# A change to a kernel

A Trainium2 kernel in raw Bass. Each change is traced through the code before it is run; then its result is given, and at the end why.

## The inputs

From the reference program:

~~~python
kernel_name = 'mk_seq_postln_d2_jaxref_r4_7f2bab'
~~~

The reference program's inputs, by name, type and shape:

~~~text
L0_attn_x: float32 [4, 1024, 256]
L0_attn_w_qkv: float32 [768, 256]
L0_attn_w_out: float32 [256, 256]
L0_ffn_W_r: float32 [256, 256]
L0_ffn_W_k: float32 [256, 256]
L0_ffn_W_v: float32 [256, 256]
L0_ffn_mu_r: float32 [256]
L0_ffn_mu_k: float32 [256]
L1_attn_Wq: float32 [256, 256]
L1_attn_bq: float32 [256]
L1_attn_Wk: float32 [256, 256]
L1_attn_bk: float32 [256]
L1_attn_Wv: float32 [256, 256]
L1_attn_bv: float32 [256]
L1_attn_Wo: float32 [256, 256]
L1_attn_bo: float32 [256]
L1_attn_random_features: float32 [16, 64]
L1_ffn_ln1_g: float32 [256]
L1_ffn_ln1_b: float32 [256]
L1_ffn_Wqkv: float32 [256, 768]
L1_ffn_Wproj: float32 [256, 256]
L1_ffn_ln2_g: float32 [256]
L1_ffn_ln2_b: float32 [256]
L1_ffn_Wgate: float32 [256, 8]
L1_ffn_W1: float32 [8, 256, 1024]
L1_ffn_b1: float32 [8, 1024]
L1_ffn_W2: float32 [8, 1024, 256]
L1_ffn_b2: float32 [8, 256]
~~~

## The kernel

This version passes the check below. Parts that the changes do not touch are left out, as marked.

~~~python
from collections import namedtuple
from contextlib import ExitStack
import numpy as np
import concourse.bass as bass
from concourse import mybir
ALU = mybir.AluOpType
ACT = mybir.ActivationFunctionType
AX = mybir.AxisListType
F32 = mybir.dt.float32
BF16 = mybir.dt.bfloat16
U32 = mybir.dt.uint32
P = 128
B, T, D = 4, 1024, 256
NT = T // P
NC = D // P
H, HD = 16, 16
HG = 4
NG = H // HG
WINDOW = 64
HALF = HD // 2
SCALE = HD ** -0.5
SLOTS = 6
KS = SLOTS * HD
KM = KS + 3
RING = 3
RING_COLUMNS = 1536
WQ = P + WINDOW
E_, F_, TOPK = 8, 1024, 2
N = B * T
CAP = 2 * N // E_
NF = F_ // P
CT = CAP // P
NEG = -2.0 ** 100
EPS = 1e-5
LEAST_IDLE = 1.0
FILLED = 0.6
# ... lines 37 to 42 stand in the diff
BANK = 512
DROPPED = 65536.0
TWO_ONES = float(np.array([0x3F803F80], np.uint32).view(np.float32)[0])
def named(things):
    return namedtuple("Named", list(things))(*things.values())
def semaphores(nc, ctx, prefix, names):
    made = {n: ctx.enter_context(nc.semaphore(f"{prefix}_{n}")) for n in names.split()}
    return named(dict(made, all=[h for n, h in made.items() if not n.endswith("_gathered")]))
def dve_chain(dve, sem):
    count = [0]
    def link(ins):
        count[0] += 1
        ins.then_inc(sem, 1)
        dve.wait_ge(sem, count[0])
    return link
Step = namedtuple("Step", "engine cost after")
class Planner:
    LATE = {"PE": 0.2, "DVE": 0.14, "ACT": 0.14, "POOL": 0.1}
    LANDING = {"load": 4.5, "spread": 2.2, "source": 4.0, "x3_in": 3.0, "x3_out": 3.0, "x4_out": 3.0, "put": 2.5, "zeros": 6.0, "expert": 8.0, "later": 5.0}
    def takes(self, x):
        return x[0] in self.TAKEN_BY and (x[0] != "values" or x[-1] == 0)
    def left_by(self, x):
        return (self.TAKEN_BY[x[0]],) + (x[1:-1] if x[0] == "values" else x[1:])
    def begin(self):
        self.steps, self.kinds = {}, {}
    def add(self, x, engine, cost, *after):
        mine = self.kinds.setdefault(x[0], [])
        self.steps[x] = Step(engine, cost, [y for y in after if y is not None] + mine[-1:])
        mine.append(x)
    def arrange(self):
        steps = self.steps
        order = {x: n for k in self.kinds.values() for n, x in enumerate(k)}
        followers = {x: [] for x in steps}
        for x, st in steps.items():
            for y in st.after:
                followers[y].append(x)
        waiting = {x: len(followers[x]) for x in steps}
        urgent, ends = {}, [x for x in steps if not followers[x]]
        while ends:
            x = ends.pop()
            st = steps[x]
            urgent[x] = st.cost + max([urgent[y] + (0.0 if steps[y].engine == st.engine else self.LANDING[x[0]]
                                                    if x[0] in self.LANDING else self.LATE[st.engine])
                                       for y in followers[x]], default=self.AHEAD.get((x[0], x[-1]), 0.0))
            for y in st.after:
                waiting[y] -= 1
                if not waiting[y]:
                    ends.append(y)
        queues = {}
        for kind, xs in self.kinds.items():
            queues.setdefault(steps[xs[0]].engine, []).append([list(reversed(xs))])
        free_at, done, banks, bank_free = {}, {}, {}, {b: 0.0 for b in self.BANKS}
        self.program = {e: [] for e in ("PE", "DVE", "ACT", "POOL", "SP")}
        self.bank, self.after, used = {}, {}, {}
        self.idle = {}
        issue_of = {self.left_by(x): x for k in self.TAKEN_BY for x in self.kinds.get(k, []) if self.takes(x)}
        now, left = 0.0, len(steps)
        while left:
            soonest, moved = None, False
            for engine, lists in queues.items():
                at = free_at.get(engine, 0.0)
                best, at = None, free_at.get(engine, 0.0)
                for (q,) in lists:
                    if not q:
                        continue
                    x = q[-1]
                    if any(y not in done for y in steps[x].after):
                        continue
                    ready = max([done[y] + (0.0 if steps[y].engine == engine else self.LANDING[y[0]] if y[0] in self.LANDING
                                            else self.LATE[steps[y].engine]) for y in steps[x].after], default=0.0)
                    if self.takes(x):
                        b = min(bank_free, key=lambda k: bank_free[k])
                        ready = max(ready, bank_free[b])
                    start = max(at, ready)
                    if start > now:
                        soonest = start if soonest is None else min(soonest, start)
                    elif best is None or urgent[x] > urgent[best[0]]:
                        best = (x, q)
                if best is not None:
                    x, q = best
# ... lines 123 to 136 left out
            if not moved:
                assert soonest is not None
                now = soonest
        self.order = order
# ... lines 141 to 155 left out
class Plan(Planner):
# ... lines 157 to 163 left out
    def __init__(self, order):
        self.batch, self.windowed = [b for b, w in order], [w for b, w in order]
        self.groups = len(order)
        self.units = [(g, h) for g in range(self.groups) for h in range(2)]
        self.of_kind = {x: [g for g in range(self.groups) if order[g] == x] for x in dict.fromkeys(order)}
# ... lines 169 to 175 left out
        self.add(("expert",), "SP", 1.5, ("power",) + self.last_piece(self.groups - 2, 1))
# ... lines 177 to 188 left out
    def count_shared(self):
        for xs in self.program.values():
            told = {}
            for x in xs:
                if x[0] in LAYER_KINDS:
                    name = SIGNAL.get(x[0], x[0])
                    self.order[x] = told.get(name, 0)
                    told[name] = self.order[x] + 1
    def query_cells(self, g, h):
        w = self.windowed[g]
        return [(t, max(P * t, BANK * h), min(BANK * (h + 1), P * t + WQ if w else T))
                for t in range(NT) if max(P * t, BANK * h) < min(BANK * (h + 1), P * t + WQ if w else T)]
    def key_spans(self, g, t):
        if self.windowed[g]:
            return [(max(0, P * t - WINDOW), P * t + P)]
        e = P * t + P
        return [(0, e)] if e <= BANK else [(0, BANK), (BANK, e)]
    def pieces(self, g, a, e):
        n = 2 if self.windowed[g] else 4 if e - a <= P else 2 if e - a <= 2 * P else 1
        return [(tuple(range(k, k + n)), a, e) for k in range(0, HG, n)]
    def final_values(self, g, h):
        return ("values",) + self.batch_of[g, h, self.query_cells(g, h)[-1][0]]
    def place_cells(self):
        self.batches, self.batch_of, self.column, self.freed_by = {}, {}, {}, {}
        at, held = 0, []
        for g, h in self.units:
            cells = self.query_cells(g, h)
            sizes = (3, 2) if len(cells) == 5 else (2,) * (len(cells) // 2)
            ends = [sum(sizes[:n + 1]) for n in range(len(sizes))]
            for n, end in enumerate(ends):
                self.batches[g, h, n] = cells[end - sizes[n]:end]
                for t, a, e in self.batches[g, h, n]:
                    if at + e - a > RING_COLUMNS:
                        at = 0
                    over = [x for x, y, z in held if y < at + e - a and z > at]
                    held = [x for x in held if x[0] not in over]
                    self.column[g, h, t], self.batch_of[g, h, t] = at, (g, h, n)
                    self.freed_by[g, h, t] = self.batch_of[over[-1]] if over else None
                    held.append(((g, h, t), at, at + e - a))
                    at += e - a
    def describe(self):
        groups, windowed, add = self.groups, self.windowed, self.add
        units = self.units
        def before(u, n):
            i = units.index(u) - n
            return units[i] if i >= 0 else None
        def name(kind, *at):
            x = (kind,) + at
            return x if x in self.steps else None
        turned, i = [], 0
        self.place_cells()
        for b in range(1, B):
            add(("source", b), "SP", 6.0, ("h_turn", 1, NC - 1, b - 1))
            for y in range(2):
                for c in range(NC):
                    add(("fetch", y, c, b), "PE", 0.435, *[] if b == EARLY else [("source", b), ("out1", 3, b - 1)])
                    add(("refill", y, c, b), "ACT", 0.52, ("fetch", y, c, b))
        def prep(j):
            b = self.batch[2 * j]
            rows = (("refill", 1, NC - 1, b) if b else None) if windowed[2 * j] else ("h_take", 1, NC - 1, b)
            for t in range(NT):
                n = NT * j + t
                add(("proj", j, t), "PE", 1.29, rows,
                    name("load", 2 * j - 1, 1, 5, None) if t == 0 else None,
                    self.final_values(2 * j - 3, 1) if j >= 2 else None)
                add(("rotate", j, t), "DVE", 0.6, ("proj", j, t), name("add", *divmod(n - 2, NT)) if n >= 2 else None)
                add(("store", j, t), "ACT", 0.2, ("rotate", j, t), self.final_values(2 * j - 3, 1) if j >= 2 else None)
                add(("add", j, t), "POOL", 0.88, ("rotate", j, t), name("turn", *divmod(n // 2 - 1, 4)) if n >= 2 else None)
                if t % 2:
                    q = t // 2
                    m = 4 * j + q
                    add(("turn", j, q), "PE", 0.435, ("add", j, t))
                    add(("high", j, q), "ACT", 0.52, ("turn", j, q), *[name("load", g, a, 5, None if g else 1)
                                                                      for g in (2 * j - 2, 2 * j - 1) if j for a in range(2)])
                    add(("rest", j, q), "DVE", 0.6, ("high", j, q), name("low", *divmod(m - 2, 4)) if m >= 2 else None)
                    add(("mid", j, q), "ACT", 0.55, ("rest", j, q))
                    add(("low", j, q), "POOL", 1.2, ("mid", j, q))
                if j == 0 and t % 4 == 3:
                    load(0, t // 4)
            for g in (2 * j, 2 * j + 1):
                if g:
                    load(g)
        def load(g, y=None):
            last = ("power",) + self.last_piece(g - RING, 1) if g >= RING else None
            q = 3 if y is None else 2 * y + 1
# ... lines 274 to 280 stand in the diff
                for a, e in self.key_spans(g, t):
                    for x in self.pieces(g, a, e):
                        mask = x[2] == P * t + P
                        n, w = len(x[0]), e - a
                        y = (("load", 0, 1, 2, t // 4) if g == 0 else ("load", g, 1, 2, None))
                        z = (("load", 0, 0, 5, t // 4) if g == 0 else ("load", g, 0, 5, None))
                        add(("max", g, t, x), "PE", n * (0.003 + (w + (w if windowed[g] else P if mask else 0)) * 0.000417), y, z)
                        add(("reduce", g, t, x), "DVE", 0.06 + n * w * 0.00104, ("max", g, t, x),
                            name("parts", g - 1, h))
            last = name("reduce", g, 4 * h + 3, self.pieces(g, *self.key_spans(g, 4 * h + 3)[-1])[-1])
            if h and not windowed[g]:
                add(("least", g, h), "DVE", 0.1, last)
                last = ("least", g, h)
            add(("parts", g, h), "POOL", 1.6, last,
                name("rows", *before(mine, 2)) if before(mine, 2) else None)
            add(("rows", g, h), "PE", 0.23, ("parts", g, h))
            add(("lines", g, h), "ACT", 0.52, ("rows", g, h), name("spread", *before(mine, 2)) if before(mine, 2) else None)
            add(("spread", g, h), "SP", 0.5, ("lines", g, h))
        def softmax(g, h):
            mine = (g, h)
            cells = self.query_cells(g, h)
            for t, a, e in cells:
                freed = self.freed_by[g, h, t]
                for x in self.pieces(g, a, e):
                    n, w = len(x[0]), e - a
                    add(("exp", g, h, t, x), "PE", n * (0.003 + w * 0.000417), ("spread", g, h), ("values",) + freed if freed else None)
                    add(("power", g, h, t, x), "ACT", 0.09 + n * w * 0.00083, ("exp", g, h, t, x),
                        ("values",) + freed if freed else None)
                edges = self.edges((g, h, t), a, e)
                if edges:
                    add(("clear", g, h, t), "POOL", 0.1 + sum(0.14 + (z - y) * HG * 0.001 for y, z, ahead in edges),
                        ("power", g, h, t, x))
                b = self.batch_of[g, h, t]
                if t == self.batches[b][-1][0]:
                    add(("values",) + b, "PE", 0.24 + sum(e - a for t, a, e in self.batches[b]) * 0.00167,
                        *[("clear", g, h, t) if self.edges((g, h, t), a, e) else ("power", g, h, t, self.pieces(g, a, e)[-1])
                          for t, a, e in self.batches[b]], name("collect", g - 1, h), ("store", g // 2, NT - 1))
            add(("collect", g, h), "ACT", 0.53, ("values",) + b, name("out", g - 1, h))
            add(("out", g, h), "PE", 0.435, ("collect", g, h),
                *([] if self.place_of(g) else [self.known("x4_out", self.batch[g] - 2)] if windowed[g] else
                  [("o_turn", 1, EARLY), ("back", self.group_of(EARLY, True, 0), 1)] if not self.batch[g] else
                  [self.known(*x, self.batch[g] - 1) for x in (("put", TOPK - 1, NT - 1), ("z_turn", 1, 1), ("x4", 3))]))
            add(("divide", g, h), "DVE", 0.7, ("out", g, h))
            if windowed[g] and self.place_of(g) == 1:
                add(("back", g - 1, h), "PE", 0.435, ("divide", g, h), self.xa_left(self.batch[g]))
                add(("keep", g - 1, h), "ACT", 0.52, ("back", g - 1, h))
        for i in range(len(LATER)):
            add(("later", i), "SP", 0.5, ("load", 0, 1, 2, 1))
        for i in range(ZERO_PIECES):
            add(("zeros", i), "SP", 0.5, ("later", len(LATER) - 1), ("divide", 1 + i // 4, i // 2 % 2))
        prep(0)
        prep(1)
        for n in range(groups + 1):
            for h in range(2):
                if n < groups:
                    unit(n, h)
                if n:
                    softmax(n - 1, h)
            if n and n % 2 == 0 and n + 2 < groups:
                prep(n // 2 + 1)
    def known(self, *x):
        return x if 0 <= x[-1] < B else None
    def describe_norm(self, b, name, after, applied):
        for h in range(2):
            self.add((name + "_var", h, b), "DVE", 0.65, (after, 2 * h + 1, b))
            self.add((name + "_root", h, b), "ACT", 0.4, (name + "_var", h, b))
            self.add((name + "_scale", h, b), "DVE", 1.1, (name + "_root", h, b))
            for out in applied:
                for t in range(4 * h, 4 * h + 2):
                    read = ((("x3_act", t, b), ("x3_dve", t + 2, b)) if out == "h" else
                            (("x4", 2 * h + 1, b),) * 2 if out == "z" else (None, None))
                    self.add((out + "_act", t, b), "ACT", 0.51, (name + "_scale", h, b), read[0])
                    self.add((out + "_dve", t + 2, b), "DVE", 0.35, (name + "_scale", h, b), read[1])
    def parts_of(self, b):
        return [range(NT)] if not self.halved(b) else [range(4), range(4, NT)]
    def part_with(self, b, t):
        return [t in tiles for tiles in self.parts_of(b)].index(True)
    def halved(self, b):
        return HALVED and b == B - 1
    def describe_route(self, b):
        add = self.add
        add(("x3_in", b), "SP", 3.0, ("x3_out", b), self.known("out1", 3, b + 1), self.known("x4_out", b - 1))
# ... lines 363 to 371 left out
        add(("x4_out", b), "SP", 0.5, ("x4", 3, b))
# ... lines 373 to 396 left out
    def describe_layer(self, b):
        def add(x, engine, cost, *after, other=()):
            self.add(x + (b,), engine, cost, *[y + (b,) if y and y[0] in LAYER_KINDS else y for y in after], *other)
# ... lines 400 to 465 left out
        add(("x3_out",), "SP", 0.5, ("x3_act", 5), ("x3_dve", 7))
# ... lines 467 to 479 left out
    def wait_bank(self, pe, x, s):
        y = self.after[x]
        if y is not None and y[0] not in LAYER_KINDS:
            x = self.left_by(y)
            pe.wait_ge({"proj": s.pj_read, "fetch": s.fetched, "max": s.max_read, "rows": s.rows_read, "turn": s.rest_done, "values": s.o_read, "exp": s.exp_done,
                        "out": s.out_read, "back": s.back_read}[y[0]], self.order[x] + 1)
        elif y is not None:
            self.done(pe, s, *self.left_by(y))
    def done(self, eng, s, *x):
        eng.wait_ge(s._asdict()[SIGNAL.get(x[0], x[0])], self.order[x] + 1)
# ... lines 490 to 515 left out
def attend_and_pass_on(nc, u, s, moe, sources, cleared, x_dram, w1_dram, w2_dram, b1_dram, b2_dram, first_weights, angles_in, later, early_in, slots_gathered, rows_put, slots_dram, z_slots, x4_dram):
    plan = Plan(ORDER)
    groups, order, windowed = plan.groups, plan.order, plan.windowed
    loaded = [h for n, h in s._asdict().items() if n.startswith("load")]
    rows_sent = (s.m_rows0, s.m_rows1)
    def o_of(g):
        return u.o if windowed[g] and plan.batch[g] != EARLY else u.y
    def in_bank(x, heads, w):
        n = len(heads)
        return u.psum[:, plan.bank[x], :].rearrange("p (h w) -> p h w", h=n)[:, :, 0:w]
    def rows_bank(x):
        return u.psum[:, plan.bank[x], :].bitcast(BF16)[:, 0:BANK]
    def split_of(q, part):
        return u.split[:, :, part, 2 * P * q:2 * P * q + 2 * P]
    def sums_of(g, h):
        return u.psum[:, plan.bank["values", g, h, 0], :]
    def turned_bank(j, q):
        return u.psum[:, plan.bank["turn", j, q], :].rearrange("p (a x) -> p a x", a=2)
    def probs_of(cell, a, e, y=None, z=None):
        at = plan.column[cell]
        return u.probs[:, :, at + (y or a) - a:at + (z or e) - a]
    def last_reduce(g, h):
        return ("reduce", g, 4 * h + 3, plan.pieces(g, *plan.key_spans(g, 4 * h + 3)[-1])[-1])
    def unit_number(g, h):
        return 2 * g + h
    def load_done(eng, g, y=None):
        if g:
            eng.wait_ge(loaded[g % RING], 16 * 2 * SLOTS * (g // RING + (g % RING > 0)))
        else:
            for n in range(2) if y is None else (y,):
                eng.wait_ge(loaded[RING + n], 16 * 2 * SLOTS)
    def done(eng, b, *x):
        plan.done(eng, s, *x, b)
    def bank_of(*x):
        return u.psum[:, plan.bank[x], :]
    def part_of(b, r):
        tiles = plan.parts_of(b)[r]
        return slice(tiles[0], tiles[-1] + 1)
    def routed_bank(kind, r, b):
        return u.psum[:, plan.bank[kind, r, b], 0:NT * E_].rearrange("p (t e) -> p t e", e=E_)
    def bank_pair(*x):
        return bank_of(*x).rearrange("p (t d) -> p t d", t=2)
    def half(h):
        return slice(BANK * h, BANK * h + BANK)
    def four(h):
        return slice(4 * h, 4 * h + 4)
    def product(pe, out, lhs, rhs, k):
        for t in range(2):
            for c in range(NC):
                ins = pe.matmul(out[:, D * t:D * t + D], lhs[:, c, P * (2 * k + t):P * (2 * k + t + 1)], rhs[:, c, :],
                                start=(c == 0), stop=(c == NC - 1))
        return ins
    def turned(pe, out, src, h, c):
        for t in range(4):
            ins = pe.transpose(out[:, P * t:P * t + P], src[:, 4 * h + t, P * c:P * c + P], u.id32[:, :])
        return ins
    def by_features(pe, out, weights, x, h, c):
        for a in range(NC):
            ins = pe.matmul(out, weights[:, a, P * c:P * c + P], x[:, a, half(h)], start=(a == 0), stop=(a == NC - 1))
        return ins
    norm_of = {"z": 1, "n1": 0, "n2": 0, "n3": 0}
    stats_of = {"z": "oc_y", "n1": "y1", "n2": "stats2", "n3": "y3"}
    which = {"z": ("z", 0), "x1": ("n1", 0), "x2": ("n2", 0), "x3": ("n3", 0), "h": ("n3", 1)}
    places = {"z": (u.y, u.y), "x1": (u.src, u.src), "x2": (u.src, u.src), "x3": (u.src, u.x3), "h": (u.src, u.src)}
    def norm_step(x):
        return x[0].split("_")[0], x[1]
    def both(name):
        return 2 if name == "n3" else 1
    sem = s._asdict()
    xa = u.xa[:, :, 1:T + 1]
    with nc.Block(no_gpsimd_drain=True) as block:
        @block.sync
        def _(sp):
            for x in plan.program["SP"]:
                kind = x[0]
                b = x[-1]
                if kind == "source":
                    done(sp, b - 1, "h_turn", 1, NC - 1)
                    sp.dma_start(u.src[:, :, :], x_dram[b:b + 1, :, :].rearrange("o (t p) d -> p (o t) d", p=P)).then_inc(s.src_in, 16)
                elif kind == "load":
                    _, g, a, slot, y = x
                    part = [slot in slots for slots in SLOTS_OF[a]].index(True)
# ... lines 598 to 603 stand in the diff
                                 ).then_inc(loaded[g % RING if g else RING + y], 16)
                elif kind == "spread":
                    _, g, h = x
                    n = unit_number(g, h)
                    sp.wait_ge(s.rows_read, n + 1)
                    sp.dma_start(u.qk[g % RING][KS:KS + 3, 0:HG, BANK * h:BANK * h + BANK], u.mrow[n % 2][0:3 * HG, :]
                                 ).then_inc(rows_sent[n % 2], 16)
                elif kind == "x3_in":
                    sp.wait_ge(s.x3_out, 16 * (b + 1))
                    if b + 1 < B:
                        done(sp, b + 1, "out1", 3)
                    if b:
                        sp.wait_ge(s.x4_out, 16 * b)
                    sp.dma_start(u.o[:, :, :], x4_dram[T * b:T * b + T, :].rearrange("(t p) d -> p t d", p=P)
                                 ).then_inc(s.x3_in, 16)
                elif kind == "x3_out":
                    done(sp, b, "x3_act", 5)
                    done(sp, b, "x3_dve", 7)
                    sp.dma_start(x4_dram[T * b:T * b + T, :].rearrange("(t p) d -> p t d", p=P), u.x3[:, :, :]
                                 ).then_inc(s.x3_out, 16)
                elif kind == "expert":
                    sp.wait_ge(s.exp_done, order[("power",) + plan.last_piece(groups - 2, 1)] + 1)
                    load_expert(sp, 0, u, moe, w1_dram, w2_dram)
                    load_biases(sp, u, moe, b1_dram, b2_dram)
                elif kind == "later":
                    load_later(sp, LATER[b], u, sources, cleared, later, slots_dram, x4_dram)
                elif kind == "zeros":
                    if not b:
                        sp.wait_ge(later, LATER_COUNT)
                    piece = E_ * CAP // ZERO_PIECES
                    sp.dma_start(z_slots[piece * b:piece * (b + 1), :].rearrange("(n p) d -> p n d", p=P),
                                 x4_dram[N:N + P, :].unsqueeze(1).broadcast_to([P, piece // P, D])).then_inc(s.zeros, 16)
                else:
                    done(sp, b, "x4", 3)
                    sp.dma_start(x4_dram[T * b:T * b + T, :].rearrange("(t p) d -> p t d", p=P), u.o[:, :, :]
                                 ).then_inc(s.x4_out, 16)
            for n in range(2):
                sp.wait_ge(rows_sent[n], 16 * groups)
            for out in s.x3_out, s.x4_out:
                sp.wait_ge(out, 16 * B)
        @block.tensor
        def _(pe):
            for x in plan.program["PE"]:
                kind = x[0]
                if x in plan.bank:
                    plan.wait_bank(pe, x, s)
                    for n in range(int(FILLED * plan.idle[x] / FILLER) if plan.idle[x] > LEAST_IDLE else 0):
                        pe.matmul(u.psum[:, plan.bank[x], 0:P], u.id16[:, :], u.id16[:, :], start=True, stop=True,
                                  skip_group_check=True)
                if kind in LAYER_KINDS:
                    out = bank_of(*x)
                    x, b = x[:-1], x[-1]
                    if kind == "oc_turn":
                        pe.wait_ge(s.out_read, order[("divide", plan.group_of(b, False, 2 * x[2] + 1), x[1])] + 1)
                        ins = turned(pe, out, u.y, *x[1:])
                    elif kind == "oc_pj":
                        done(pe, b, "oc_take", x[1] // 2, 1)
                        ins = product(pe, out, u.xtr, u.wproj, x[1])
                    elif kind == "z_turn":
                        done(pe, b, "z_act", 4 * x[1] + 1)
                        done(pe, b, "z_dve", 4 * x[1] + 3)
                        ins = turned(pe, out, u.y, *x[1:])
                    elif kind == "logits":
                        tiles = plan.parts_of(b)[x[1]]
                        done(pe, b, "z_take", tiles[-1] // 4, 1)
                        n = P * len(tiles) // 2
                        for side in range(2):
                            for c in range(NC):
                                k = NC * side + c
                                ins = pe.matmul(out[32 * k:32 * k + 32, 0:n], u.wgate[:, c, :],
                                                u.xtr[:, c, P * tiles[0] + n * side:P * tiles[0] + n * side + n],
                                                start=True, stop=True, tile_position=(0, 32 * k), skip_group_check=True)
                    elif kind == "choose":
                        done(pe, b, "logit_take", x[1])
                        tiles = plan.parts_of(b)[x[1]]
                        n = len(tiles) // 2
                        for i, t in enumerate(tiles):
                            at = P * (tiles[0] + i % n)
                            ins = pe.matmul(out[:, E_ * t:E_ * t + E_], u.xtr[:, 0, at:at + P], u.pairs[:, i // n, :],
                                            start=True, stop=True)
# ... lines 684 to 692 left out
                    elif kind == "o_turn":
                        pe.wait_ge(s.out_read, order[("divide", plan.group_of(b, True, NG - 1), x[1])] + 1)
                        ins = turned(pe, out, u.y if b == EARLY else u.o, x[1], 1)
                    elif kind == "pj":
                        done(pe, b, "o_take", x[1] // 2)
                        pe.wait_ge(s.back_read, order[("keep", plan.group_of(b, True, 0), x[1] // 2)] + 1)
# ... lines 699 to 754 left out
                n = order[x]
                q = u.qk[g % RING]
# ... lines 757 to 791 left out
                elif kind == "max":
# ... lines 793 to 795 left out
                    last = e == P * t + P
# ... lines 797 to 799 left out
                    elif last:
# ... lines 801 to 803 left out
                    for i, h in enumerate(heads):
                        ins = pe.matmul(out[:, i, :], q[0:KS, h, P * t:P * t + P], q[0:KS, HG + h, a:e],
                                        start=not last, stop=True, skip_group_check=True)
# ... lines 807 to 820 left out
                elif kind == "values":
# ... lines 822 to 824 left out
                    for t, a, e in plan.batches[x[1:]]:
                        cell = (g, h2, t)
                        if plan.edges(cell, a, e):
                            pe.wait_ge(s.cleared, order[("clear",) + cell] + 1)
                        else:
                            pe.wait_ge(s.exp_done, order[("power",) + cell + (plan.pieces(g, a, e)[-1],)] + 1)
# ... lines 831 to 842 left out
                elif kind == "back":
                    y = x[2]
                    pe.wait_ge(s.out_read, order[("divide", g + 1, y)] + 1)
# ... lines 846 to 852 left out
        def _(act):
            link = dve_chain(act, s.act_link)
            def take(b, x, turn, out, gain=None, offset=None):
                _, h, c = x
                done(act, b, turn, h, c)
                if gain is None:
                    return act.activation(out, bank_of(turn, h, c, b), ACT.Copy)
                return act.activation(out, bank_of(turn, h, c, b), ACT.Identity, scale=gain[:, c:c + 1], bias=offset[:, c:c + 1])
            for x in plan.program["ACT"]:
# ... lines 862 to 944 left out
                n = order[x]
                if kind == "power":
# ... lines 947 to 950 left out
                    if freed and heads[0] == 0:
                        act.wait_ge(s.pv_done, order[("values",) + freed] + 1)
                    act.activation(probs_of((g, h2, t), a, e)[:, heads[0]:heads[-1] + 1, :], bank, ACT.Exp,
                                   scale=SCALE).then_inc(s.exp_done, 1)
                elif kind == "store":
                    act.wait_ge(s.product_done, n + 1)
                    if g >= 2:
                        act.wait_ge(s.pv_done, order[plan.final_values(2 * g - 3, 1)] + 1)
# ... lines 959 to 977 left out
                elif kind == "collect":
                    h2 = x[2]
                    act.wait_ge(s.pv_done, order[plan.final_values(g, h2)] + 1)
                    if g:
                        act.wait_ge(s.out_ready, order[("out", g - 1, h2)] + 1)
# ... lines 983 to 1001 left out
        def _(dve):
# ... lines 1003 to 1010 left out
            for x in plan.program["DVE"]:
# ... lines 1012 to 1185 left out
                n = order[x]
# ... lines 1187 to 1213 left out
                elif kind == "least":
                    dve.wait_ge(s.max_read, order[last_reduce(g, 1)] + 1)
                    m = u.mneg[:, :, 4:8]
                    dve.tensor_tensor(m, m, u.mhalf[:, :, :], ALU.min).then_inc(s.least_done, 1)
                elif kind == "divide":
# ... lines 1219 to 1221 left out
                    if not windowed[g] and not plan.place_of(g) and not b:
                        done(dve, EARLY, "o_turn", 1)
                        dve.wait_ge(s.back_ready, order[("back", plan.group_of(EARLY, True, 0), 1)] + 1)
# ... lines 1225 to 1240 left out
        def _(pool):
            link = dve_chain(pool, s.chain)
            def parts_of_maxima(n, g, h):
                if h and not windowed[g]:
                    pool.wait_ge(s.least_done, order[("least", g, h)] + 1)
                else:
                    pool.wait_ge(s.max_read, order[last_reduce(g, h)] + 1)
# ... lines 1248 to 1259 left out
            for x in plan.program["POOL"]:
# ... lines 1261 to 1298 left out
                n = order[x]
                if x[0] == "clear":
                    _, g, h2, t = x
                    a, e = [c[1:] for c in plan.query_cells(g, h2) if c[0] == t][0]
                    pool.wait_ge(s.exp_done, order[("power", g, h2, t, plan.pieces(g, a, e)[-1])] + 1)
# ... lines 1304 to 1333 left out
ROUND_SEMS = (LAYER_SEMS + " back_ready pj_ready pj_read product_done added turned high_done rest_done mid_done low_done "
            "src_in turned_back fetched back_read rows_ready rows_read max_ready max_read least_done m_parts m_rows0 m_rows1 "
            "exp_ready exp_done cleared pv_done o_read out_ready out_read chain " + " ".join(f"load{n}_in" for n in range(RING + 2)))
# ... lines 1337 to 1359 left out
def attention_buffers(nc, ctx, u):
# ... lines 1361 to 1376 left out
    for name, shape, dtype, n in (("product", [P, 2, 4, HG * HD], F32, 2), ("rot", [P, 2, P], F32, 2), ("mparts", [P, 3 * 3 * HG + P], BF16, 2),
                                  ("mrow", [3 * HG, BANK], BF16, 2),
                                  ("rest", [P, 2, 2 * P], F32, 2),
                                  ("qk", [P, 2 * HG, T], BF16, RING)):
# ... lines 1381 to 1391 left out
def take_turned(act, dst, u, s, before, gain=None, offset=None, chunks=range(NC)):
    for h in range(2):
        for n, c in enumerate(chunks):
            act.wait_ge(s.turned, before + len(chunks) * h + n + 1)
            d = dst[:, c, BANK * h:BANK * h + BANK]
            if gain is None:
# ... lines 1398 to 1422 left out
LAST_SEMS = ("var_ready ln_done root_ready scale_ready act_ready dve_ready out_done "
# ... lines 1424 to 1434 left out
def experts(nc, u, s, last, slots_gathered, rows_put, slots_dram, z_slots, w1_dram, b1_dram, w2_dram, b2_dram, x4_dram, out_dram):
    weights_in = (s.w0_in, s.w1_in)
    gathered = ((s.x0_gathered, s.x1_gathered), (s.x2_gathered, s.x3_gathered))
    rows_in = [h for n, h in last._asdict().items() if n.startswith("x")]
    with nc.Block() as block:
        @block.sync
        def _(sp):
# ... lines 1442 to 1460 left out
            for h in range(HALVES):
                for applied in last.act_ready, last.dve_ready:
                    sp.wait_ge(applied, h + 1)
                sp.dma_start(rows(out_dram.rearrange("b t d -> (b t) d"), h), u.rows[:, 4 * h:4 * h + 4, :]
                             ).then_inc(last.out_done, 16)
            sp.wait_ge(last.out_done, 16 * HALVES)
        @block.gpsimd
        def _(pool):
# ... lines 1469 to 1507 left out
            for h in range(HALVES):
                four = slice(4 * h, 4 * h + 4)
                root, scales = u.last_root[:, four], u.scales[:, four]
                pool.wait_ge(last.root_ready, h + 1)
# ... lines 1512 to 1516 left out
                pool.tensor_scalar(u.shifts[:, four], u.shifts[:, four], -1.0, None, ALU.mult).then_inc(last.scale_ready, 1)
        @block.tensor
        def _(pe):
# ... lines 1520 to 1661 left out
            begun = 0
            for part, whole in enumerate((LAST_PIECES[:2], LAST_PIECES[2:3], LAST_PIECES[3:])):
                ahead = min(NF * (part + 1) + 2, len(parts))
                for k in range(begun, ahead):
                    last_hidden(k, *parts[k])
                begun = ahead
# ... lines 1668 to 1671 left out
        def _(act):
# ... lines 1673 to 1743 left out
            def apply(h):
                act.wait_ge(last.scale_ready, h + 1)
# ... lines 1746 to 1748 left out
                ins.then_inc(last.act_ready, 1)
            act.preload_act_table_set("natural_log_exp_and_others")
            for h in range(HALVES):
                four = slice(4 * h, 4 * h + 4)
                act.wait_ge(last.var_ready, h + 1)
                act.activation(u.last_ln[:, four], u.last_var[:, four], ACT.Ln).then_inc(last.ln_done, 1)
                act.wait_ge(last.ln_done, h + 1)
                act.activation(u.last_root[:, four], u.last_ln[:, four], ACT.Exp, scale=-0.5).then_inc(last.root_ready, 1)
# ... lines 1757 to 1760 left out
        def _(dve):
# ... lines 1762 to 1890 left out
            def apply(h):
                dve.wait_ge(last.scale_ready, h + 1)
                i = 4 * h + 3
                dve.tensor_scalar(u.rows[:, i, :], u.rows[:, i, :], u.last_mv[:, i, 0:1], u.scales[:, i:i + 1],
                                  ALU.subtract, ALU.mult).then_inc(last.dve_ready, 1)
            for h in range(HALVES):
# ... lines 1897 to 1903 left out
                dve.tensor_scalar(u.last_var[:, 4 * h:4 * h + 4], u.last_mv[:, 4 * h:4 * h + 4, 1], EPS, None, ALU.add
                                  ).then_inc(last.var_ready, 1)
# ... lines 1906 to 1908 left out
def lasting_buffers(nc, ctx, u):
# ... lines 1910 to 1915 left out
    free = [(GROUPS - n) % RING for n in (3, 2)]
# ... lines 1917 to 1976 left out
def set_up(nc, ctx, made, a, first_weights, angles_in, cleared, early_in):
    u = named(made)
    loaded = ctx.enter_context(nc.semaphore("weights_in"))
# ... lines 1980 to 1989 left out
    with nc.Block(no_gpsimd_drain=True) as block:
        @block.sync
        def _(sp):
# ... lines 1993 to 1995 left out
            sp.dma_start(u.rft[:, :].rearrange("p (j d) -> p j d", d=HD), a["rft"].unsqueeze(1).broadcast_to([64, P // HD, HD])
                         ).then_inc(loaded, 16)
            sp.dma_start(u.blocks[:, :], a["blocks"]).then_inc(loaded, 16)
            sp.dma_start(tables, a["tables"]).then_inc(loaded, 16)
# ... lines 2000 to 2003 left out
        def _(dve):
# ... lines 2005 to 2016 left out
            dve.wait_ge(loaded, 16 * count)
# ... lines 2018 to 2023 left out
        def _(pool):
            for i in range(RING):
                pool.memset(u.qk[i][KS:KS + 32, HG:2 * HG, :].rearrange("p a t -> p (a t)").bitcast(F32), TWO_ONES).then_inc(ones_in, 1)
            pool.wait_ge(ones_in, RING)
        @block.tensor
        def _(pe):
            turn_tiles(pe, u.src, u, s, rows_in)
            pe.wait_ge(loaded, 16 * count)
# ... lines 2032 to 2035 left out
def two_layers(nc, a, out):
# ... lines 2037 to 2039 left out
    with ExitStack() as ctx:
# ... lines 2041 to 2046 left out
        last = semaphores(nc, ctx, "last", LAST_SEMS)
# ... lines 2048 to 2060 left out
        with ExitStack() as layer:
# ... lines 2062 to 2093 left out
            experts(nc, u, moe, last, slots_gathered, rows_put, slots_dram, z_slots, a["W1"], a["b1"], a["W2"], a["b2"], x4_dram, out)
# ... lines 2095 to 2129 left out
~~~

## The check

Each version is built for the chip and then run in the instruction-level simulator with its race detector on. The run must end, and the outputs must be finite and agree with the reference within bounds. A version can fail by a data race, a semaphore race, a deadlock, NaN or inf, wrong values, a read of memory that it has not written, or a refusal by the build. The simulator fills memory that was never written with NaN and refuses most reads of bytes that still belong to an earlier tile.

## Change 1, to the kernel above

~~~diff
--- before.py
+++ after.py
@@ -37,6 +37,7 @@
 FILLER = 0.064
 EARLY = 1
 ZERO_PIECES = 32
+IN_FLIGHT = 3
 WARM = 14
 LAST_WARM = 100
 HALVED = True
@@ -274,7 +275,7 @@
             for part, kind in enumerate(("high", "mid", "low")):
                 for a in range(2):
                     for slot in SLOTS_OF[a][part]:
-                        add(("load", g, a, slot, y), "SP", 0.55 if y is not None else 1.05, (kind, g // 2, q), last)
+                        add(("load", g, a, slot, y), "SP", 0.55 if y is not None else 1.7, (kind, g // 2, q), last)
         def unit(g, h):
             mine = (g, h)
             for t in range(4 * h, 4 * h + 4):
@@ -598,6 +599,9 @@
                     sp.wait_ge((s.high_done, s.mid_done, s.low_done)[part], 4 * (g // 2) + (4 if y is None else 2 * y + 2))
                     if g >= RING:
                         sp.wait_ge(s.exp_done, order[("power",) + plan.last_piece(g - RING, 1)] + 1)
+                    begun = order[x] - order["load", g, 0, 0, y]
+                    if g and begun >= IN_FLIGHT:
+                        sp.wait_ge(loaded[g % RING], 16 * (2 * SLOTS * (g // RING + (g % RING > 0) - 1) + begun - IN_FLIGHT + 1))
                     cols = slice(0, T) if y is None else slice(BANK * y, BANK * y + BANK)
                     sp.dma_start(u.qk[g % RING][HD * slot:HD * slot + HD, HG * a:HG * a + HG, cols],
                                  u.split[HG * HD * (g % 2):HG * HD * (g % 2 + 1), a, part, cols]
~~~

### Trace

1. The hunks, in order.
- Hunk 1 adds the constant `IN_FLIGHT = 3`.
- Hunk 2 raises the planner cost of a whole-group `("load", g, a, slot, None)` step on SP from 1.05 to 1.7. It touches `plan.program`, `plan.bank` and `plan.order` through `arrange`.
- Hunk 3 adds `begun` and a new `sp.wait_ge(loaded[g % RING], ...)` before the load DMA into `u.qk[g % RING]` for `g > 0`. It touches the semaphores `load0_in`, `load1_in` and `load2_in`. It adds no buffer and no access pattern.

2. Does the key `order["load", g, 0, 0, y]` exist? It is evaluated for every load, including `g == 0`. `load` adds `("load", g, a, slot, y)` for each slot in `SLOTS_OF[a][part]`. `load_done` counts `2 * SLOTS` = 12 DMAs per group, six per `a`, over rows `HD * slot`, so slot 0 with `a = 0` is among them. Group 0 is loaded with y = 0 and y = 1, and later groups with y = None. The key uses the step's own y, so it is found.

3. Is slot 0 the first load of its group? `SLOTS_OF` is not printed. The printed dependencies name `("load", g, 0, 5, None)` and `("load", g, 1, 2, None)` as late ones, which says nothing about slot 0's place. `order` numbers steps within a kind, and `add` chains them with `mine[-1:]`, so a group's 12 loads are consecutive on SP. If slot 0 is first, `begun` runs 0 to 11. If it is not first, `begun` is smaller throughout and the waits are fewer.

4. Who increments `loaded[g % RING]`? The line is `.then_inc(loaded[g % RING if g else RING + y], 16)`. Group 0 uses `loaded[3]` and `loaded[4]`. So `loaded[1]` counts groups 1, 4, 7, `loaded[2]` counts 2, 5, 8, and `loaded[0]` counts 3, 6, 9. Each group adds 12 × 16 = 192.

5. The base of the new wait is `192 * (g // 3 + (g % 3 > 0) - 1)`. For g = 1, 2 and 3 it is 0. For g = 4 and g = 6 it is 192. These agree with `load_done`, which waits for the base plus 192.

6. Can the wait block for ever? For g = 1 the wait value is 16 at `begun` = 3, 80 at `begun` = 7 and 144 at `begun` = 11. At those points SP has issued 3, 7 and 11 DMAs of this group, worth 48, 112 and 176. Each value is reachable from DMAs already issued, and those DMAs wait on nothing further. No deadlock arises here.

7. Which increments meet the wait? Take g = 1 at `begun` = 3. Loads 0, 1 and 2 were issued back to back. Between them stand only waits on `high_done`, `mid_done` or `low_done`, and none on `load1_in`. All three are in flight on the same semaphore, and the wait asks for 16 of a possible 48. The Trainium skill, "DMA: Bandwidth & Descriptors", states that HWDGE completion is not FIFO per issuing engine. It also states that with two DMAs in flight on one semaphore, the later one's increments can fill a count before the earlier one has landed. The value 16 can therefore come from load 0, load 1, load 2 or a mix of them. At `begun` = 4 the value 32 is met by any two of four. At `begun` = 11 the value 144 is met by any nine of eleven. This is a wait that different increments can meet, and it occurs in every group from g = 1 on, whatever the schedule. It would also occur with a later slot 0, as long as any `begun` reaches 3.

8. Does it endanger data? The new wait only throttles issue. The readers of `u.qk` still go through `load_done`, which waits for the full 192 per group, a value reached only when all 12 loads have landed. The DMA behind the wait writes rows `HD * slot` and heads `HG * a`, disjoint from its siblings. The fault lies in the semaphore count, not in the bytes.

9. Does hunk 2 open a race elsewhere? The cost moves the steps within each engine's program and may change PSUM bank choices. Waits are computed from `order`, `plan.bank` and `plan.after` after arranging, and `wait_bank` waits for the bank's previous reader. The bank bookkeeping in lines 123 to 136 and many engine bodies are left out, so full independence from the schedule cannot be shown. No printed line fails under the new order.

10. Weighing. The key lookup holds and the counts are reachable, so neither a build refusal nor a hang follows. Data stays guarded by `load_done`. The partial wait `sp.wait_ge(loaded[g % RING], ...)` with three unordered DMAs in flight is certain on every schedule and is first met at the fourth load of group 1. A fault from the new schedule is only possible and ranks below it. The forecast is a semaphore race.

Verdict before the run: it fails with a semaphore race (chance of passing: 12 in 100).

### Result

The version failed with a semaphore race.

~~~text
SemaphoreRace: SP (I-199) waits for semaphore $169 round_load1_in >= 16, which can be met by SP (I-192) (incremented it to 16) and also by SP (I-196) (incremented it to 48): on hardware the wait may pass after either.
~~~

## Trying a fix

Step 7 found this fault. I-199 is its fourth-load wait of group 1, `round_load1_in >= 16`; I-192 is the first load (to 16) and I-196 the third (to 48). A repair must count every load already issued: waiting after each `IN_FLIGHT` loads keeps the limit without new semaphores.

~~~diff
--- before.py
+++ after.py
@@ -601,6 +601,6 @@
                         sp.wait_ge(s.exp_done, order[("power",) + plan.last_piece(g - RING, 1)] + 1)
                     begun = order[x] - order["load", g, 0, 0, y]
-                    if g and begun >= IN_FLIGHT:
-                        sp.wait_ge(loaded[g % RING], 16 * (2 * SLOTS * (g // RING + (g % RING > 0) - 1) + begun - IN_FLIGHT + 1))
+                    if g and begun and begun % IN_FLIGHT == 0:
+                        sp.wait_ge(loaded[g % RING], 16 * (2 * SLOTS * (g // RING + (g % RING > 0) - 1) + begun))
                     cols = slice(0, T) if y is None else slice(BANK * y, BANK * y + BANK)
                     sp.dma_start(u.qk[g % RING][HD * slot:HD * slot + HD, HG * a:HG * a + HG, cols],
~~~

For group 1 the waits ask for 48, 96 and 144 at `begun` 3, 6 and 9, exactly the total of all loads issued until then. No choice of increments remains, later ones follow the wait, and at most three loads are in flight. The values are reachable, so no deadlock is added. The remaining risk is the new order from cost 1.7, which may expose a fault in left-out lines; this weighs less than the closed fault. Chance of passing: 86 in 100.

The patched version passed the check.

The run finds no fault in the waits for 48, 96 and 144, values that it does not print, and no second fault with cost 1.7 kept, though no run tested that hunk alone; the patched version was not run on a chip. The patch cures the fault but gives up the rolling window: each batch drains first. "At most three loads are in flight" holds within a group: three from each of two groups may overlap, and group 0 is unthrottled. "Must count every load" is too strong: separate semaphores would also do.

## Why change 1 failed

The rule is in the message and in the Trainium skill, "DMA: Bandwidth & Descriptors": a later DMA's increments can fill a shared semaphore's count. Before the change the printed waits, in `load_done`, asked only for whole groups of 12 loads, multiples of 192.

On a chip the wait could pass on mixed increments (not run), but it guards no bytes: a group's loads write disjoint rows and heads, and `load_done` keeps the full count, so only the checker objects.

The trace in hindsight. Step 7 decided it. Step 3's "consecutive on SP" holds only among `load` steps: `arrange` may place other SP kinds between them. The failing run settles step 2's key lookup, which rested on the unprinted `SLOTS_OF`, and fits step 3's case of slot 0 coming first. Step 8 rested on calls to `load_done` that are left out. Step 9's doubt about the 1.7 cost is answered for the patched version, which keeps that cost and passed.

To carry over. When a change adds a wait to limit how many DMAs are in flight, compare the waited value with the total of all increments already issued on that semaphore. With several of those DMAs still in flight and unordered, a value that counts only some of them can be met by different DMAs, even when the wait guards no data.
